# A change to a kernel

A Trainium2 kernel in raw Bass. Each change is traced through the code before it is run; then its result is given, and at the end why.

## The inputs

The reference program's inputs, by name, type and shape:

~~~text
L0_attn_x: float32 [2, 2048, 256]
L0_attn_Wq1: float32 [256, 256]
L0_attn_Wq2: float32 [256, 256]
L0_attn_Wk1: float32 [256, 256]
L0_attn_Wk2: float32 [256, 256]
L0_attn_Wv: float32 [256, 512]
L0_attn_Wo: float32 [512, 256]
L0_attn_lq1: float32 [16, 16]
L0_attn_lk1: float32 [16, 16]
L0_attn_lq2: float32 [16, 16]
L0_attn_lk2: float32 [16, 16]
L0_ffn_w1_w: float32 [1024, 256]
L0_ffn_w1_s: float32 [1024]
L0_ffn_w2_w: float32 [1024, 256]
L0_ffn_w2_s: float32 [1024]
L0_ffn_h1_w: float32 [1024, 1024]
L0_ffn_h1_s: float32 [1024]
L0_ffn_h2_w: float32 [1024, 1024]
L0_ffn_h2_s: float32 [1024]
L0_ffn_w3_w: float32 [256, 1024]
L0_ffn_w3_s: float32 [256]
~~~

## The kernel

This version passes the check below. Parts that the changes do not touch are left out, as marked.

~~~python
import math
from contextlib import ExitStack
import concourse.bass as bass
from concourse import mybir
F32 = mybir.dt.float32
F32R = mybir.dt.float32r
BF16 = mybir.dt.bfloat16
I32 = mybir.dt.int32
ACT = mybir.ActivationFunctionType
ALU = mybir.AluOpType
AXIS = mybir.AxisListType
BATCH, SEQ, EMBED = 2, 2048, 256
HEADS, HEAD_DIM = 16, 16
VALUE_DIM = 2 * HEAD_DIM
HIDDEN = 1024
TOKENS = BATCH * SEQ
PARTS = 128
TILE = 512
SUBS = TILE // PARTS
TILES = TOKENS // TILE
BLOCKS = TOKENS // PARTS
EC = EMBED // PARTS
HC = HIDDEN // PARTS
VC = HEADS * VALUE_DIM // PARTS
KEY_BLOCKS = SEQ // PARTS
QUERY_TILES = SEQ // TILE
# ... lines 27 to 31 left out
SCORE_ROWS = 3 * HEAD_DIM
SHIFT_ROWS = 2
STACK_ROWS = SCORE_ROWS + SHIFT_ROWS
HALF_ROWS = 64
ONES_ROW = 32
KINDS = ("q1", "q2", "k1", "k2")
CHUNK = HIDDEN
FFN_CHUNKS = {"w1t": (0, 2), "w2t": (2, 4), "h1t": (4, 12), "h2t": (12, 20), "w3t": (20, 22)}
CHUNKS = 22
EARLY_CHUNKS = 7
LAYERS = 2 * HC
# ... lines 43 to 48 left out
def layer_kernel(nc, x, xt, wqk, wv, wo, lq1, lk1, lq2, lk2, ffn, scales, s3, out):
    qk_raw = nc.dram_tensor("qk_raw", (2, EMBED, 2, TOKENS), F32, kind="Internal").ap()
# ... lines 51 to 53 left out
    diffs = nc.dram_tensor("diffs", (BLOCKS, PARTS, HEADS, VALUE_DIM), F32, kind="Internal").ap()
    with ExitStack() as ctx:
        def sb(name, shape, dt=F32):
            return ctx.enter_context(nc.sbuf_tensor(name, shape, dt))
        keep = dict(
            scales=sb("scales", [PARTS, 4, HC]), counts=sb("counts", [PARTS, 2 * CHUNKS]), wide_col=sb("wide_col", [PARTS, 2]),
            s3=sb("s3", [PARTS, EMBED]),
            ident=sb("ident", [PARTS, PARTS]), neg_lam=sb("neg_lam", [PARTS, HEADS]),
            bound=sb("bound", [PARTS, 2]), exact=sb("exact", [PARTS, 1], I32), wide=sb("wide", [PARTS, 1], I32),
            low_rows=sb("low_rows", [PARTS, 2]), shift_row=sb("shift_row", [PARTS, 1]), safe_row=sb("safe_row", [PARTS, 1]),
# ... lines 64 to 68 left out
        sems, finish_credits = finish_sems(finish)
        max_sems, max_credits = maximum_sems(finish)
        attn_sems, attn_credits = attention_sems(finish)
        with nc.sbuf_tensor("ffn_f", [PARTS, CHUNKS, CHUNK], F32) as whole_w:
# ... lines 73 to 126 left out
class Room:
# ... lines 128 to 133 left out
    def sb(self, name, shape, dt=F32):
        return self.ctx.enter_context(self.nc.sbuf_tensor(f"{self.phase}_{name}", shape, dt))
    def twins(self, name, shape):
        with self.nc.sbuf_tensor(f"{self.phase}_{name}_raw", shape, F32) as raw:
# ... lines 138 to 148 left out
def project_programs(nc, sem_room, keep, rounded, heads, xt_in, wqk_in, wv_in, lam_in, ffn, ffn_s, qk_raw, values, shift, ones, later_credits):
    scales, s3 = ffn_s
    M_TILES = len(KINDS) * EC
    BANKS = 4
# ... lines 153 to 155 left out
    LAST = TILES - 1
# ... lines 157 to 160 left out
        v_sb = [room.sb(f"v{u}", [PARTS, HEADS, SUBS, VALUE_DIM]) for u in range(2)]
# ... lines 162 to 177 left out
        ident = keep["ident"]
# ... lines 179 to 199 left out
        exp_done = sem_room.sem("exp_done")
# ... lines 201 to 395 left out
                        nc.vector.scalar_tensor_tensor(keep["neg_lam"][:, :], lam_exp[:, 1, :], -LAM_INIT, lam_exp[:, 0, :], ALU.add, ALU.subtract).then_inc(lam_done, 1)
# ... lines 397 to 473 left out
PIECE = TILE
# ... lines 475 to 487 left out
    heads = dict(
        q_raw=[], q=[], k_raw=[], k=[], v=[],
        spare=room.sb("spare", [PARTS, 2, PIECE], F32R),
    )
# ... lines 492 to 496 left out
        raw, stack = room.twins(f"{name}{u}", [PARTS, TOKENS])
# ... lines 498 to 504 left out
MAX_CHUNKS = [(qb, s, c) for qb in range(KEY_BLOCKS) for s in range(2) for c in range(qb // SUBS + 1)]
MAX_BANKS = 4
MAX_CUTS = 3
MAX_STORES = 2 * 16
def maximum_sems(room):
    sems = {name: room.sem(f"max_{name}") for name in
            ("const_done", "loaded", "halved", "scored", "bank_free", "reduced", "row_ready", "transposed", "cut", "stored", "first_loaded", "maximised")}
    credits = [(sems["bank_free"], MAX_BANKS), (sems["scored"], 1), (sems["cut"], MAX_CUTS), (sems["stored"], MAX_STORES), (sems["transposed"], 1)]
    return sems, credits
def maximum_programs(nc, keep, sems, heads, qk_raw, shift, ones, values_copied):
    CHUNKS = MAX_CHUNKS
    NCH = len(CHUNKS)
    BANKS = MAX_BANKS
# ... lines 518 to 522 left out
    const_done, loaded, halved, scored, bank_free, reduced, row_ready, transposed, cut, stored, first_loaded, maximised = (
        sems[name] for name in ("const_done", "loaded", "halved", "scored", "bank_free", "reduced", "row_ready", "transposed", "cut", "stored", "first_loaded", "maximised"))
# ... lines 525 to 575 left out
                    nc.tensor.transpose(t_ps[:, :], row_max[:, :], keep["ident"][:, :]).then_inc(transposed, 1)
# ... lines 577 to 608 left out
PROBS = 4
# ... lines 610 to 612 left out
def split_buffers(nc):
    with Room(nc, "split") as room:
        early = early_buffers(room)
        split = finish_buffers(room, early)
# ... lines 617 to 621 left out
def early_buffers(room):
    def split(name, shape):
        return [room.sb(f"{name}{k}", shape, F32R) for k in range(2)]
    early = dict(normed_t=split("normed_t", [PARTS, VC * PARTS]), heads=room.sb("heads", [PARTS, SUBS, HEADS * VALUE_DIM]),
# ... lines 626 to 629 left out
        early[name] = room.sb(name, [PARTS, SUBS * HEADS])
    early["norm"] = norm_buffers(room, "mid")
    return early
def norm_buffers(room, which):
    return dict(
        stats=room.sb(f"{which}_stats", [PARTS, SUBS, 6]), mean_var=room.sb(f"{which}_mean_var", [PARTS, SUBS, 2]),
        var=room.sb(f"{which}_var", [PARTS, SUBS]), root=room.sb(f"{which}_root", [PARTS, SUBS]),
        quotient=room.sb(f"{which}_quotient", [PARTS, SUBS]), rstd=room.sb(f"{which}_rstd", [PARTS, SUBS]),
# ... lines 638 to 651 stand in the diff
    PAIR_AT = (2, 6, 7, 10)
    STEPS = []
    for t in range(QUERY_TILES):
# ... lines 655 to 657 left out
        STEPS += [(t, blocks) for blocks in order]
    END = [max(k for k, (t, _) in enumerate(STEPS) if t == tile) for tile in range(QUERY_TILES)]
    UNITS = []
    for k, (t, blocks) in enumerate(STEPS):
        UNITS += [(k, [0, 1])] if blocks[0] == SUBS * t + SUBS // 2 else [(k, [0]), (k, [1])]
# ... lines 663 to 669 stand in the diff
    SLOTS = 3
# ... lines 671 to 676 stand in the diff
        t, blocks = STEPS[k]
        offs = [max(0, j - SUBS * t) * PARTS for j in blocks]
        place = TILE - sum(TILE - off for off in offs)
        places = []
        for j, off in zip(blocks, offs):
            places.append((j, off, TILE - off, place))
            place += TILE - off
        return places
    CORNERS = [[place for j, _, _, place in laid(k) if j >= SUBS * STEPS[k][0]] for k in range(len(STEPS))]
    with Room(nc, "attn") as room:
        q_sb, k_sb, v_sb, spare = (heads[name] for name in ("q", "k", "v", "spare"))
# ... lines 688 to 710 stand in the diff
        KNOWN = LAST * D
        WIDE_AT = END[1] + 2
        EARLY = {END[1] + 4: [("turn", 0)], END[1] + 7: [("project", 0)], END[1] + 8: [("turn", 1)], END[1] + 10: [("project", 1)],
# ... lines 714 to 720 stand in the diff
        PIECE_ORDER = [(0, 0), (0, 1), (1, 0), (1, 1), (0, 2), (1, 2), (0, 3), (1, 3)]
        CUT_ORDER = [(name, b * QUERY_TILES + t) for b, t in PIECE_ORDER for name in ("k", "q")]
        CUTS_UP_TO = [2 * (max(n for n, (_, tile) in enumerate(PIECE_ORDER) if tile <= t) + 1) for t in range(QUERY_TILES)]
        BATCH_BEGINS = [2 * min(n for n, (batch, _) in enumerate(PIECE_ORDER) if batch == b) for b in range(BATCH)]
        CUTS = len(CUT_ORDER)
        HALVES = 2 * (CHUNKS - EARLY_CHUNKS)
# ... lines 727 to 732 left out
        def if_wide(eng, wide, name, late, late_all, load):
            with eng.If(wide == 0):
                finish[0][name](eng, late)
            with eng.If(wide != 0):
                late_all()
                eng.drain()
                eng.sem_inc(wide_begun, 1)
                eng.wait_ge(wide_begun, ENGINES)
                load()
                finish[1][name](eng, None)
        def no_part():
            return None
        def load_wide(eng):
# ... lines 746 to 761 stand in the diff
                        sp.wait_ge(compared, n)
                    k, cols = half_chunk(n)
                    sp.dma_start(stage, ffn[k, :, cols]).then_inc(w_loaded, 16)
            def load_whole():
                for k in range(CHUNKS):
                    sp.dma_start(whole_w[:, k, :], ffn[k]).then_inc(wide_loaded, 16)
                sp.wait_ge(wide_loaded, 16 * CHUNKS)
            def late():
                store_rest(LAST)
                sp.wait_ge(stored, STORES + STORES * HEADS)
            def head(h, u, r, first, last):
                if last:
                    sp.wait_ge(probs_free, PROBS + NS * h)
                    sp.dma_start(early["mid"][:, :, :], x.rearrange("b (t s p) e -> (b t) p s e", s=SUBS, p=PARTS)[0]).then_inc(x_in, 16)
                    sp.dma_start(early["wo_raw"][:, :, :], wo.rearrange("(c p) n -> p c n", p=PARTS)).then_inc(wo_in, 16)
# ... lines 777 to 782 stand in the diff
                    load_shift(sp.dma_start, q_raw[1 - u], shift, stacks_loaded[1 - u][0], h + 1, slice(0, TOKENS))
                    for b in range(BATCH):
                        load_stacks(sp.dma_start, q_raw[1 - u], k_raw[1 - u], qk_raw, ones, stacks_loaded[1 - u][b], h + 1, STACK_ROWS, slice(b * SEQ, (b + 1) * SEQ))
                    sp.wait_ge(probs_free, PROBS + NS * h)
                    sp.dma_start(v_sb[1 - u][:, :, :], values[h + 1]).then_inc(values_loaded[1 - u], 16)
# ... lines 788 to 794 stand in the diff
            sp.wait_ge(stored, STORES + STORES * LAST)
            wide = load_wide(sp)
            sp.wait_ge(probs_free, PROBS + NS * HEADS)
            if_wide(sp, wide, "sync", late, late, load_whole)
            sp.wait_ge(out_stored, OUT_STORED)
        def gpsimd_program(pool):
            for h in range(HEADS):
                for k in range(NS):
                    if not CORNERS[k]:
                        continue
                    pool.wait_ge(exp_done, NU * h + LAST_UNIT[k] + 1)
                    pool.sem_inc(mask_begun, 1)
                    for place in CORNERS[k]:
# ... lines 808 to 813 stand in the diff
            if_wide(pool, load_wide(pool), "gpsimd", None, no_part, no_part)
        def scalar_program(act):
            for h in range(HEADS):
                for n, (k, batches) in enumerate(UNITS):
                    start = laid(k)[0][3]
                    width = TILE - start
# ... lines 820 to 826 left out
        def tensor_program(pe, exact):
            def turn_ident(times):
                for _ in range(times):
                    nc.tensor.transpose(sums_ps[1][:, 0:PARTS], keep["ident"][:, :], keep["ident"][:, :])
            def scores(h, u, r, first, n):
                k, batches = UNITS[n]
                t, blocks = STEPS[k]
# ... lines 834 to 850 left out
                for i, b in enumerate(batches):
                    for j, off, width, place in laid(k):
                        col = i * (TILE - start) + place - start
                        for s in range(2):
                            rows = slice(s * HALF_ROWS, s * HALF_ROWS + STACK_ROWS)
                            last = nc.tensor.matmul(s_ps[(NU * h + n) % SLOTS][:, s, col:col + width],
# ... lines 857 to 859 left out
            def weigh(h, u, k):
                t, blocks = STEPS[k]
                sums = sums_ps[t % 2]
                if h == 0 and k == 0:
                    pe.wait_ge(*begun["v0_copied"])
                pe.wait_ge(exp_done, NU * h + LAST_UNIT[k] + 1)
                if CORNERS[k]:
                    pe.wait_ge(masked, MASKS[-1] * h + MASKS[k])
                if blocks[0] == 0:
                    pe.wait_ge(sums_bank_free, NT * h + t + 1)
# ... lines 870 to 886 stand in the diff
                    pe.wait_ge(sums_bank_free, NT * LAST + (2 + 2 if s == 0 else 2 + 3))
                else:
                    pe.wait_ge(early_added, s)
                for c in range(VC):
                    last = nc.tensor.transpose(sums_ps[1 - s // 2][:, c * PARTS:(c + 1) * PARTS], early["heads"][:, s, c * PARTS:(c + 1) * PARTS], keep["ident"][:, :])
                last.then_inc(early_turned, 1)
            def project(s):
# ... lines 894 to 896 left out
                for c in range(VC):
                    for i, (a, b) in enumerate(EARLY_PASSES):
                        last = nc.tensor.matmul(sums_ps[1 - s // 2][:, 0:EMBED], early["normed_t"][a][:, c * PARTS:(c + 1) * PARTS], early["wo"][b][:, c, :],
                                                start=(c == 0 and i == 0), stop=(c == VC - 1 and i == len(EARLY_PASSES) - 1))
                last.then_inc(early_projected, 1)
            def turn_mid(c):
# ... lines 903 to 905 left out
                else:
                    pe.wait_ge(exp_done, NU * HEADS - SLOTS + 1)
                for s in range(SUBS):
                    last = nc.tensor.transpose(MID_BANKS[c][:, s * PARTS:(s + 1) * PARTS], early["mid"][:, s, c * PARTS:(c + 1) * PARTS], keep["ident"][:, :])
                last.then_inc(early_turned, 1)
            def use(h, u, first, k):
                if k < 0:
                    if first:
# ... lines 914 to 923 stand in the diff
            def head(h, u, r, first, last):
                for k in range(NS):
                    for n, (step, _) in enumerate(UNITS):
                        if step == k:
                            scores(h, u, r, first, n)
                    use(h, u, first, k - LAG)
                if last:
                    for k in range(NS - LAG, NS - 1):
                        use(h, u, first, k)
            if exact:
                pe.wait_ge(maximised, 1)
# ... lines 935 to 943 stand in the diff
                    rows = slice(s * HALF_ROWS + ONES_ROW, (s + 1) * HALF_ROWS)
                    both = q_sb[0][rows, :].rearrange("p (b n) -> p b n", b=BATCH)[:, :, bass.ts(t, TILE)]
                    nc.vector.tensor_scalar(both, both.bitcast(F32), keep["shift_add"][rows, 0:1], None, ALU.add).then_inc(shift_added, 1)
            def finish_query_rows():
                nc.vector.scalar_tensor_tensor(keep["query_rows"][:, :], keep["safe_row"][:, :], -1.0, keep["shift_add"][:, :], ALU.mult, ALU.add).then_inc(shift_ready, 1)
                dve.wait_ge(shift_ready, 1)
                nc.vector.tensor_tensor(keep["query_rows"][:, :], keep["query_rows"][:, :], keep["low_rows"][:, 0:1], ALU.add).then_inc(shift_ready, 1)
# ... lines 951 to 960 left out
            def round_half(n):
# ... lines 962 to 965 left out
                nc.vector.scalar_tensor_tensor(stage, rounded[:, k, cols].bitcast(F32), 1.0, stage, ALU.mult, ALU.not_equal,
                                               accum_out=keep["counts"][:, EARLY_CHUNKS + n:EARLY_CHUNKS + n + 1]).then_inc(compared, 1)
            def sum_counts():
                dve.wait_ge(compared, HALVES)
                nc.vector.tensor_reduce(keep["wide_col"][:, 0:1], keep["counts"][:, 0:EARLY_CHUNKS + HALVES], AXIS.X, ALU.add).then_inc(wide_ready, 1)
# ... lines 971 to 1002 stand in the diff
                nc.vector.tensor_scalar(rows[:, :, D - 1], total[:, :], -1.0, None, ALU.mult).then_inc(vec, 1)
# ... lines 1004 to 1023 stand in the diff
                nc.vector.tensor_copy(early["wo"][0][:, :, :], early["wo_raw"][:, :, :]).then_inc(early_wo_high, 1)
                dve.wait_ge(early_wo_high, 1)
                nc.vector.tensor_tensor(early["wo"][1][:, :, :], early["wo_raw"][:, :, :], early["wo"][0][:, :, :].bitcast(F32), ALU.subtract).then_inc(early_wo_low, 1)
            def inverse_root(var, root, quotient, rstd, steps, first):
                nc.vector.tensor_scalar(root[:, :].bitcast(I32), var[:, :].bitcast(I32), 0.5, ROOT_BITS, ALU.mult, ALU.add).then_inc(steps, 1)
                for i in range(ROOT_STEPS):
                    dve.wait_ge(steps, first + 3 * i + 1)
                    nc.vector.reciprocal(quotient[:, :], root[:, :]).then_inc(steps, 1)
                    dve.wait_ge(steps, first + 3 * i + 2)
                    nc.vector.tensor_tensor(quotient[:, :], quotient[:, :], var[:, :], ALU.mult).then_inc(steps, 1)
                    dve.wait_ge(steps, first + 3 * i + 3)
                    nc.vector.scalar_tensor_tensor(root[:, :], quotient[:, :], 4.0 ** i, root[:, :], ALU.mult, ALU.add).then_inc(steps, 1)
                dve.wait_ge(steps, first + 3 * ROOT_STEPS + 1)
                nc.vector.reciprocal(rstd[:, :], root[:, :]).then_inc(steps, 1)
                dve.wait_ge(steps, first + 3 * ROOT_STEPS + 2)
            def early_rstd():
# ... lines 1040 to 1046 stand in the diff
                nc.vector.scalar_tensor_tensor(rows, rows, 2.0 ** ROOT_STEPS * (1.0 - LAM_INIT), rstd, ALU.mult, ALU.mult).then_inc(early_normed, 1)
            def early_split(n, high, low):
                bank = sums_ps[1 - n // 2][:, :] if n < SUBS else MID_BANKS[n - SUBS]
# ... lines 1050 to 1070 left out
            def early_mid_norm():
# ... lines 1072 to 1077 left out
                for s in range(SUBS):
                    nc.vector.tensor_scalar(early["mid"][:, s, :], early["mid"][:, s, :], bufs["mean_var"][:, s, 0:1], bufs["rstd"][:, s:s + 1],
                                            ALU.subtract, ALU.mult).then_inc(early_mid_ready, 1)
            def early_xt(c):
                early_split(SUBS + c, early["xt"][0][:, c, :], early["xt"][1][:, c, :])
# ... lines 1083 to 1104 stand in the diff
                set_wide()
                early_heads(3)
                early_add(3)
                early_mid_stats()
# ... lines 1109 to 1123 stand in the diff
                    begun["wait_placed"](dve, TILES - 1, name)
                    cut_piece(nc, dve, heads[f"{name}_raw"][0][:, bass.ts(TILES - 1, TILE)], heads[name][0][:, bass.ts(TILES - 1, TILE)], spare[:, 0, :],
# ... lines 1126 to 1130 left out
            add_shift(0)
            add_shift(1)
# ... lines 1133 to 1139 stand in the diff
                cut_stacks(h + 1, 1 - h % 2, range(CUTS // 2, CUTS))
                if 2 * h < HALVES:
                    round_half(2 * h)
                tile(h, 3)
# ... lines 1144 to 1150 stand in the diff
    heads_loaded = room.sem("heads_loaded")
    x_loaded = [room.sem(f"x_loaded{u}") for u in range(2)]
# ... lines 1153 to 1165 left out
        vec=room.sem(f"{which}_vec"), aggr_begun=room.sem(f"{which}_aggr_begun"), var_ready=room.sem(f"{which}_var_ready"),
# ... lines 1167 to 1182 left out
    stored = room.sem("stored")
    credits = [(summed, 2), (xt_ready, EC), (gelu_done, LAYERS), (hid_low, LAYERS), (y_free, 2 * SUBS), (stored, 16)]
# ... lines 1185 to 1187 left out
def finish_buffers(room, early):
    split = early is not None
    D = VALUE_DIM
    HALF = SUBS // 2
# ... lines 1192 to 1196 left out
        bufs["heads"] = room.sb("heads", [PARTS, SUBS, HEADS * D])
    bufs["square"] = [room.sb(f"square{n}", [PARTS, HEADS, D]) for n in range(2)]
    bufs["head_var"] = room.sb("head_var", [PARTS, SUBS * HEADS])
# ... lines 1200 to 1215 left out
def finish_programs(nc, keep, sems, bufs, split, weights, attn_sems, x, wo, diffs, out):
# ... lines 1217 to 1219 left out
    D = VALUE_DIM
    HALF = SUBS // 2
# ... lines 1222 to 1227 left out
    diffs_stored, diffs_ahead, early_low = attn_sems["stored"], attn_sems["ahead_stored"], attn_sems["early_low"]
# ... lines 1229 to 1232 left out
     gated_high, gated_low, hid_projected, gelu_done, hid_high, hid_low, y_projected, y_free, stored) = sems
# ... lines 1234 to 1236 left out
    LAST = TILES - 1
# ... lines 1238 to 1269 left out
        def tile(t, u, r, prior, more):
            if more:
                sp.wait_ge(normed_turned, SUBS * t + SUBS)
                load_heads(t + 1)
            if split and not prior:
                late()
            if prior:
                if more:
                    sp.wait_ge(y_added, SUBS * t)
                    load_x(t + 1, 1 - u)
                store(t - 1)
# ... lines 1281 to 1294 left out
        def tile(t, u, r, prior, more):
            if more:
                squares(t + 1)
        all_tiles(pool, lambda: None, tile, lambda: None)
    def tensor_program(pe, late):
        ident = keep["ident"]
        def turn_heads(n, s):
# ... lines 1302 to 1306 left out
            for c in range(VC):
                last = nc.tensor.transpose(turn_ps[s % 2][:, c * PARTS:(c + 1) * PARTS], heads_sb[:, s, c * PARTS:(c + 1) * PARTS], ident[:, :])
            last.then_inc(normed_turned, 1)
        def project(n, s):
# ... lines 1311 to 1313 left out
            for c in range(VC):
                for k, (a, b) in enumerate(PASSES):
                    last = nc.tensor.matmul(y_ps[s // HALF][:, s % HALF, :], normed_t[a][:, c * PARTS:(c + 1) * PARTS], wo_p[b][:, c, :],
                                            start=(c == 0 and k == 0), stop=(c == VC - 1 and k == len(PASSES) - 1))
            last.then_inc(projected, 1)
        def turn_mid(n, u):
            pe.wait_ge(norm_sems["mid"]["ready"], SUBS * n + SUBS)
            for c in range(EC):
                for s in range(SUBS):
                    last = nc.tensor.transpose(turn_ps[c][:, s * PARTS:(s + 1) * PARTS], mid[u][:, s, c * PARTS:(c + 1) * PARTS], ident[:, :])
                last.then_inc(mid_turned, 1)
        def begin():
# ... lines 1326 to 1338 left out
                   (1, 0): [(project, 1), (turn_heads, 3)], (1, 1): [(project, 2)], (1, 2): [(project, 3)]}
        def tile(t, u, r, prior, more):
# ... lines 1341 to 1348 stand in the diff
                    pe.wait_ge(gated, HC * t + m - 1)
                for w, bank in zip(("w1t", "w2t"), pair):
                    for c in range(EC):
                        for k in range(CUTS):
                            last = nc.tensor.matmul(bank[:, :], weights[w][:, c, m * PARTS:(m + 1) * PARTS], xt[k][:, c, :],
                                                    start=(c == 0 and k == 0), stop=(c == EC - 1 and k == CUTS - 1))
                last.then_inc(up_projected, 1)
            for layer, (w, hid, ready, first) in enumerate([("h1t", hid_a, gated_ready, HC * t), ("h2t", hid_b, hid_ready, LAYERS * t + LAYERS)]):
                for m in range(HC):
                    n = layer * HC + m
                    if n < 4:
                        pe.wait_ge(gated, HC * t + HC - 1 + n // 2)
                    else:
                        pe.wait_ge(gelu_done, LAYERS * t + LAYERS + n - 3)
                    for c in range(HC):
                        if m == 0:
                            pe.wait_ge(ready, first + c + 1)
                        for k in range(CUTS):
                            last = nc.tensor.matmul(hid_ps[m % 4][:, :], weights[w][:, c, m * PARTS:(m + 1) * PARTS], hid[k][:, c, :],
                                                    start=(c == 0 and k == 0), stop=(c == HC - 1 and k == CUTS - 1))
                    last.then_inc(hid_projected, 1)
                    if more:
                        for step, s in BETWEEN.get((layer, m), []):
                            step(t + 1, s)
                        if (layer, m) == (1, 6):
                            turn_mid(t + 1, 1 - u)
            for s, chunks in [(0, range(HC - 1)), (1, range(HC - 1)), (0, [HC - 1]), (1, [HC - 1]), (2, range(HC)), (3, range(HC))]:
                if 0 in chunks:
                    pe.wait_ge(y_free, SUBS * t + 2 * SUBS + max(0, s - 1))
                for c in chunks:
                    if s == 0:
                        pe.wait_ge(hid_ready, LAYERS * t + LAYERS + HC + c + 1)
                    for k in range(CUTS):
                        last = nc.tensor.matmul(y_ps[s % 2][:, s // 2, :], hid_a[k][:, c, s * PARTS:(s + 1) * PARTS], weights["w3t"][:, c, :],
                                                start=(c == 0 and k == 0), stop=(c == HC - 1 and k == CUTS - 1))
                if HC - 1 in chunks:
                    last.then_inc(y_projected, 1)
# ... lines 1386 to 1423 left out
        def tile(t, u, r, prior, more):
            for m in range(HC + 1):
                n = HC * t + m
                if m < HC:
                    act.wait_ge(up_projected, n + 1)
                    if m >= 2:
                        act.wait_ge(gated, n - 1)
                    nc.scalar.activation(gate[m % 2][:, :], hid_ps[2 * (m % 2)][:, :], ACT.Silu, scale=keep["s1"][:, m:m + 1]).then_inc(gate_ready, 1)
                if m > 0 and split:
                    act.wait_ge(gated, n)
                    nc.scalar.copy(hid_a[0][:, m - 1, :], whole[(m - 1) % 2][:, :]).then_inc(gated_high, 1)
            for layer, (hid, s) in enumerate([(hid_b, "hs1"), (hid_a, "hs2")]):
                for m in range(HC):
                    n = layer * HC + m
                    act.wait_ge(hid_projected, LAYERS * t + n + 1)
                    if split:
                        if n < 2:
                            act.wait_ge(gated_low, HC * t + HC - 1 + n)
                        else:
                            act.wait_ge(hid_low, LAYERS * t + LAYERS + n - 1)
                    gelu = whole[m % 2][:, :] if split else hid[0][:, m, :]
                    nc.scalar.activation(gelu, hid_ps[m % 4][:, :], ACT.Gelu, scale=keep[s][:, m:m + 1]).then_inc(gelu_done, 1)
                    if split:
                        act.wait_ge(gelu_done, LAYERS * t + LAYERS + n + 1)
                        nc.scalar.copy(hid[0][:, m, :], whole[m % 2][:, :]).then_inc(hid_high, 1)
                    if (layer, m) == (0, 2):
                        if more:
                            head_root_of(t + 1)
                        if prior:
                            norm_root_of("y", t - 1)
                    if more:
                        if (layer, m) in BETWEEN:
                            copy_heads(t + 1, BETWEEN[layer, m])
                        if (layer, m) == (1, 4):
                            norm_root_of("mid", t + 1)
            if more:
                high_xt(t + 1)
        all_tiles(act, begin, tile, last_roots)
    def vector_program(dve, late):
# ... lines 1463 to 1492 left out
            dve.wait_ge(sems["vec"], v0 + SUBS)
# ... lines 1494 to 1496 left out
            dve.wait_ge(sems["vec"], v0 + 2 * SUBS)
# ... lines 1498 to 1503 left out
            nc.vector.reciprocal(quotient[:, :], root[:, :]).then_inc(sems["vec"], 1)
            dve.wait_ge(sems["vec"], v0 + 1)
            nc.vector.tensor_tensor(quotient[:, :], quotient[:, :], bufs["var"][:, :], ALU.mult).then_inc(sems["vec"], 1)
            dve.wait_ge(sems["vec"], v0 + 2)
            nc.vector.tensor_tensor(quotient[:, :], quotient[:, :], root[:, :], ALU.add).then_inc(sems["vec"], 1)
            dve.wait_ge(sems["vec"], v0 + 3)
            nc.vector.tensor_scalar(quotient[:, :], quotient[:, :], 0.5, None, ALU.mult).then_inc(sems["vec"], 1)
            dve.wait_ge(sems["vec"], v0 + 4)
            nc.vector.reciprocal(bufs["rstd"][:, :], quotient[:, :]).then_inc(sems["vec"], 1)
            dve.wait_ge(sems["vec"], v0 + 5)
# ... lines 1514 to 1539 left out
            dve.wait_ge(sems["vec"], v0 + HALF)
            for s in range(HALF * half, HALF * (half + 1)):
                nc.vector.bn_aggr(bufs["mean_var"][:, s, :], bufs["stats"][:, s, :]).then_inc(sems["vec"], 1)
            dve.wait_ge(sems["vec"], v0 + 2 * HALF)
# ... lines 1544 to 1550 left out
            nc.vector.reciprocal(quotient[:, cols], root[:, cols]).then_inc(sems["vec"], 1)
            dve.wait_ge(sems["vec"], v0 + 1)
            nc.vector.tensor_tensor(quotient[:, cols], quotient[:, cols], bufs["var"][:, cols], ALU.mult).then_inc(sems["vec"], 1)
            dve.wait_ge(sems["vec"], v0 + 2)
            nc.vector.tensor_tensor(quotient[:, cols], quotient[:, cols], root[:, cols], ALU.add).then_inc(sems["vec"], 1)
            dve.wait_ge(sems["vec"], v0 + 3)
            nc.vector.tensor_scalar(quotient[:, cols], quotient[:, cols], 0.5, None, ALU.mult).then_inc(sems["vec"], 1)
            dve.wait_ge(sems["vec"], v0 + 4)
            nc.vector.reciprocal(bufs["rstd"][:, cols], quotient[:, cols]).then_inc(sems["vec"], 1)
            dve.wait_ge(sems["vec"], v0 + 5)
# ... lines 1561 to 1563 left out
        def begin():
# ... lines 1565 to 1567 left out
                                   (mid_sems["vec"], 2 * SUBS + 5), (mid_sems["aggr_begun"], 1), (mid_sems["var_ready"], 1), (mid_sems["ready"], SUBS)])
# ... lines 1569 to 1573 left out
            mid_stats(0, 0)
            norm_apply("mid", 0, mid[0])
# ... lines 1576 to 1583 stand in the diff
                        if m < 2:
                            dve.wait_ge(hid_low, LAYERS * t + LAYERS)
# ... lines 1586 to 1588 left out
                    nc.vector.scalar_tensor_tensor(product, hid_ps[2 * (m % 2) + 1][:, :], keep["s2"][:, m:m + 1], gate[m % 2][:, :],
                                                   ALU.mult, ALU.mult).then_inc(gated, 1)
                if m > 0 and split:
                    dve.wait_ge(gated_high, n)
# ... lines 1593 to 1599 stand in the diff
                        dve.wait_ge(diffs_ahead, DIFFS_AHEAD)
                        dve.wait_ge(diffs_stored, DIFFS_STORED)
# ... lines 1602 to 1630 left out
        def end():
# ... lines 1632 to 1634 left out
    return dict(sync=sync_program, gpsimd=gpsimd_program, tensor=tensor_program, scalar=scalar_program, vector=vector_program,
                stored=(stored, 16 + 16 * (TILES + 1)))
# ... lines 1637 to 1645 left out
        turned = rows_first(np.asarray(inputs[f"L0_ffn_{name}_w"]).T).reshape(PARTS, -1, CHUNK)
# ... lines 1647 to 1669 left out
~~~

## The check

Each version is built for the chip and then run in the instruction-level simulator with its race detector on. The run must end, and the outputs must be finite and agree with the reference within bounds. A version can fail by a data race, a semaphore race, a deadlock, NaN or inf, wrong values, a read of memory that it has not written, or a refusal by the build. The simulator fills memory that was never written with NaN and refuses most reads of bytes that still belong to an earlier tile.

## Change 1, to the kernel above

~~~diff
--- before.py
+++ after.py
@@ -638,14 +638,14 @@
     )
 def attention_sems(room):
     sems = {name: room.sem(f"attn_{name}") for name in
-            ("scored", "exp_done", "mask_begun", "masked", "probs_free", "sums_copied", "turned", "sums_bank_free", "vec", "diff_ready", "stored",
+            ("scored", "exp_done", "mask_begun", "masked", "probs_free", "sums_bank_free", "vec", "diff_ready", "stored",
              "shift_ready", "shift_added", "cut_high", "cut_done", "w_loaded", "w_rounded", "compared", "wide_ready", "wide_reduced",
-             "head_squared", "head_summed", "x_in", "wo_in", "heads_in", "heads_whole", "early_wo_high", "early_wo_low", "early_var_ready",
+             "known_squared", "known_summed", "last_squared", "last_summed", "first_stored", "x_in", "wo_in", "heads_in", "heads_whole", "early_wo_high", "early_wo_low", "early_var_ready",
              "early_vec", "early_normed", "early_turned", "early_high", "early_low", "early_projected", "early_added", "early_mid_vec", "early_mid_var_ready",
              "early_mid_ready", "wide_set", "wide_begun", "wide_loaded", "ahead_stored")}
     sems["values_loaded"] = [room.sem(f"attn_values_loaded{u}") for u in range(2)]
     sems["stacks_loaded"] = [[room.sem(f"attn_stacks_loaded{u}{b}") for b in range(BATCH)] for u in range(2)]
-    credits = [(sems["probs_free"], PROBS), (sems["sums_bank_free"], 2), (sems["turned"], 1), (sems["stored"], 16 * BATCH)]
+    credits = [(sems["probs_free"], PROBS), (sems["sums_bank_free"], 2), (sems["known_summed"], 1), (sems["stored"], 16 * BATCH)]
     return sems, credits
 def attention_programs(nc, begun, maximised, keep, sems, heads, early, qk_raw, shift, ones, values, ffn, rounded, whole_w, x, wo, diffs, finish):
     SINGLE_AT = (1, 1, 1, 11)
@@ -663,7 +663,6 @@
     NU = len(UNITS)
     LAST_UNIT = [max(n for n, (step, _) in enumerate(UNITS) if step == k) for k in range(len(STEPS))]
     LAG = 3
-    TURN_LAG = 2
     MASKS = [sum(j >= SUBS * t for t, blocks in STEPS[:k + 1] for j in blocks) for k in range(len(STEPS))]
     NS = len(STEPS)
     NT = QUERY_TILES
@@ -671,6 +670,9 @@
     FILLED_UNITS = 4
     FILL_TURNS = 3
     D = VALUE_DIM
+    HALF_TILE = TILE // 2
+    GROUPS = TILE // (2 * D)
+    ROWS = BATCH * D
     VEC = 5
     LAST = HEADS - 1
     def laid(k):
@@ -688,23 +690,23 @@
         q_raw, k_raw = heads["q_raw"], heads["k_raw"]
         stage = spare[:, 1, :].bitcast(F32)
         probs = [room.sb(f"probs{n}", [PARTS, BATCH, 2, TILE]) for n in range(PROBS)]
-        sums_sb = room.sb("sums_sb", [PARTS, TILE])
-        raw = room.sb("raw", [PARTS, SUBS * BATCH, 2, D])
-        recip = room.sb("recip", [PARTS, SUBS * BATCH, 2])
-        total = room.sb("total", [PARTS, SUBS * BATCH])
-        diff = room.sb("diff", [PARTS, KEY_BLOCKS * BATCH, D])
+        raw = room.sb("raw", [PARTS, 2, GROUPS, D])
+        recip = room.sb("recip", [PARTS, 2, GROUPS])
+        total = room.sb("total", [PARTS, GROUPS])
+        diff = room.sb("diff", [PARTS, NT * GROUPS, D])
         head_square = room.sb("head_square", [PARTS, SUBS, D])
+        known_square = room.sb("known_square", [PARTS, LAST, D])
         head_var = room.sb("head_var", [PARTS, SUBS * HEADS])
         s_ps = [room.ps(f"s_ps{n}", [PARTS, 2, TILE]) for n in range(SLOTS)]
         sums_ps = [room.ps(f"sums_ps{n}", [PARTS, TILE]) for n in range(2)]
-        (scored, exp_done, mask_begun, masked, probs_free, sums_copied, turned, sums_bank_free, vec, diff_ready, stored,
+        (scored, exp_done, mask_begun, masked, probs_free, sums_bank_free, vec, diff_ready, stored,
          shift_ready, shift_added, cut_high, cut_done, w_loaded, w_rounded, compared, wide_ready, wide_reduced, stacks_loaded, values_loaded) = (sems[name] for name in (
-             "scored", "exp_done", "mask_begun", "masked", "probs_free", "sums_copied", "turned", "sums_bank_free", "vec", "diff_ready", "stored",
+             "scored", "exp_done", "mask_begun", "masked", "probs_free", "sums_bank_free", "vec", "diff_ready", "stored",
              "shift_ready", "shift_added", "cut_high", "cut_done", "w_loaded", "w_rounded", "compared", "wide_ready", "wide_reduced",
              "stacks_loaded", "values_loaded"))
-        (head_squared, head_summed, x_in, wo_in, heads_in, heads_whole, early_wo_high, early_wo_low, early_var_ready, early_vec, early_normed,
+        (known_squared, known_summed, last_squared, last_summed, first_stored, x_in, wo_in, heads_in, heads_whole, early_wo_high, early_wo_low, early_var_ready, early_vec, early_normed,
          early_turned, early_high, early_low, early_projected, early_added, early_mid_vec, early_mid_var_ready, early_mid_ready, wide_set, wide_begun, wide_loaded) = (sems[name] for name in (
-             "head_squared", "head_summed", "x_in", "wo_in", "heads_in", "heads_whole", "early_wo_high", "early_wo_low", "early_var_ready", "early_vec", "early_normed",
+             "known_squared", "known_summed", "last_squared", "last_summed", "first_stored", "x_in", "wo_in", "heads_in", "heads_whole", "early_wo_high", "early_wo_low", "early_var_ready", "early_vec", "early_normed",
              "early_turned", "early_high", "early_low", "early_projected", "early_added", "early_mid_vec", "early_mid_var_ready", "early_mid_ready", "wide_set", "wide_begun", "wide_loaded"))
         ahead_stored = sems["ahead_stored"]
         STORES = 16 * BATCH
@@ -714,7 +716,8 @@
                  END[2] + 3: [("turn", 2)], END[2] + 5: [("project", 2)], END[2] + 6: [("turn", 3)], END[2] + 8: [("project", 3)],
                  END[2] + 12: [("mid", 0), ("mid", 1)]}
         MID_BANKS = [sums_ps[0][:, :], s_ps[(NU * HEADS - SLOTS) % SLOTS][:, 0, :]]
-        LAST_ROWS = SUBS * (NT - 1)
+        LAST_GROUPS = GROUPS * (NT - 1)
+        SQUARES_AT = END[1]
         ENGINES = 5
         out_stored, OUT_STORED = finish[0]["stored"]
         TAIL = 2
@@ -746,16 +749,20 @@
             eng.wait_ge(wide_set, 1)
             return eng.value_load(keep["wide"][0:1, 0:1])
         def sync_program(sp):
-            def store_rows(h, rows, done):
+            def store_rows(h, b, begin, end, done):
+                to = diffs[b * KEY_BLOCKS:(b + 1) * KEY_BLOCKS, :, h, :].rearrange("k (g p) n -> p (k g) n", p=ROWS)
+                sp.dma_start(to[:, begin:end, :], diff[b * ROWS:(b + 1) * ROWS, begin:end, :]).then_inc(done, 16)
+            def store_first(h):
+                sp.wait_ge(diff_ready, NT * h + 1)
+                store_rows(h, 0, 0, GROUPS, first_stored)
+            def store_ahead(h, last):
+                sp.wait_ge(diff_ready, NT * h + NT - 1)
                 for b in range(BATCH):
-                    sp.dma_start(diffs[b * KEY_BLOCKS + rows.start:b * KEY_BLOCKS + rows.stop, :, h, :].rearrange("k p n -> p k n"),
-                                 diff[:, :, :].rearrange("p (k b) n -> p k b n", b=BATCH)[:, rows, b, :]).then_inc(done, 16)
-            def store_ahead(h):
-                sp.wait_ge(diff_ready, NT * h + NT - 1)
-                store_rows(h, slice(0, LAST_ROWS), ahead_stored)
+                    store_rows(h, b, GROUPS if last and b == 0 else 0, LAST_GROUPS, ahead_stored)
             def store_rest(h):
                 sp.wait_ge(diff_ready, NT * h + NT)
-                store_rows(h, slice(LAST_ROWS, KEY_BLOCKS), stored)
+                for b in range(BATCH):
+                    store_rows(h, b, LAST_GROUPS, NT * GROUPS, stored)
             def load_half(n):
                 if n < HALVES:
                     if n > 0:
@@ -777,6 +784,9 @@
                     store_rest(h - 1)
                     sp.wait_ge(ahead_stored, STORES * LAST)
                     sp.dma_start(early["heads"][:, :, 0:KNOWN], diffs[0:SUBS].rearrange("s p h d -> p s (h d)")[:, :, 0:KNOWN]).then_inc(heads_in, 16)
+                    store_first(h)
+                    sp.wait_ge(first_stored, 16)
+                    sp.dma_start(early["heads"][:, :, KNOWN:KNOWN + D], diffs[0:SUBS].rearrange("s p h d -> p s (h d)")[:, :, KNOWN:KNOWN + D]).then_inc(heads_whole, 16)
                 else:
                     if not first:
                         sp.wait_ge(scored, NU * h)
@@ -788,7 +798,7 @@
                     if not first:
                         store_rest(h - 1)
                 load_half(2 * h)
-                store_ahead(h)
+                store_ahead(h, last)
                 load_half(2 * h + 1)
             all_heads(head)
             sp.wait_ge(ahead_stored, STORES * HEADS)
@@ -808,6 +818,12 @@
                         corner = probs[k % PROBS][:, :, :, place:place + PARTS].rearrange("p b s n -> p (b s) n")
                         pool.affine_select(out=corner, in_=corner, compare_op=ALU.is_ge, fill=0.0, base=0,
                                            pattern=[[0, 2 * BATCH], [1, PARTS]], channel_multiplier=-1).then_inc(masked, 1)
+                    if h == LAST and k == SQUARES_AT:
+                        pool.wait_ge(heads_in, 16)
+                        for s in range(SUBS):
+                            pool.wait_ge(known_summed, s + 1)
+                            known = early["heads"][:, s, 0:KNOWN].rearrange("p (h d) -> p h d", d=D)
+                            pool.tensor_tensor(known_square[:, :, :], known, known, ALU.mult).then_inc(known_squared, 1)
                     if h == LAST and k == WIDE_AT:
                         pool.wait_ge(wide_ready, 1)
                         pool.partition_all_reduce(keep["wide_col"][:, 1:2], keep["wide_col"][:, 0:1], PARTS, bass.bass_isa.ReduceOp.max).then_inc(wide_reduced, 1)
@@ -870,17 +886,14 @@
                     if h == LAST and t == NT - 1:
                         pe.wait_ge(early_added, SUBS // 2)
                 for j, off, width, place in laid(k):
-                    for b in range(BATCH):
-                        for s in range(2):
-                            c = 2 * b + s
-                            last = nc.tensor.matmul(sums[c * D:(c + 1) * D, off:TILE], v_sb[u][:, b * KEY_BLOCKS + j, :], probs[k % PROBS][:, b, s, place:place + width],
-                                                    start=(j == 0), stop=(k == END[t] and j == blocks[-1]))
+                    for s in range(2):
+                        for b in range(BATCH):
+                            alternate = probs[k % PROBS][:, b, s, place:place + width].rearrange("p (g r n) -> p g r n", r=2, n=D)
+                            for r in range(2):
+                                c = 2 * b + r
+                                last = nc.tensor.matmul(sums[c * D:(c + 1) * D, s * HALF_TILE + off // 2:(s + 1) * HALF_TILE], v_sb[u][:, b * KEY_BLOCKS + j, :],
+                                                        alternate[:, :, r, :], start=(j == 0 and s == 0), stop=(k == END[t] and j == blocks[-1] and s == 1))
                 last.then_inc(probs_free, 1)
-            def turn(h, t):
-                pe.wait_ge(sums_copied, NT * h + t + 1)
-                for i in range(SUBS):
-                    last = nc.tensor.transpose(sums_ps[t % 2][:, i * PARTS:(i + 1) * PARTS], sums_sb[:, i * PARTS:(i + 1) * PARTS], keep["ident"][:, :])
-                last.then_inc(turned, 1)
             def turn_heads(s):
                 pe.wait_ge(early_normed, s + 1)
                 if s in (0, SUBS // 2):
@@ -914,10 +927,6 @@
                         return
                     h, u, k = h - 1, 1 - u, k + NS
                 weigh(h, u, k)
-                if k - TURN_LAG in END:
-                    turn(h, END.index(k - TURN_LAG))
-                elif k - TURN_LAG + NS in END and not first:
-                    turn(h - 1, END.index(k - TURN_LAG + NS))
                 if h == LAST:
                     for what, n in EARLY.get(k, []):
                         {"turn": turn_heads, "project": project, "mid": turn_mid}[what](n)
@@ -935,9 +944,7 @@
             all_heads(head)
             wide = load_wide(pe)
             use(LAST, LAST % 2, False, NS - 1)
-            def late():
-                turn(LAST, NT - 1)
-            if_wide(pe, wide, "tensor", late, late, lambda: pe.wait_ge(wide_loaded, 16 * CHUNKS))
+            if_wide(pe, wide, "tensor", None, no_part, lambda: pe.wait_ge(wide_loaded, 16 * CHUNKS))
         def vector_program(dve, exact):
             def add_shift(t):
                 for s in range(2):
@@ -971,32 +978,26 @@
             def set_wide():
                 dve.wait_ge(wide_reduced, 1)
                 nc.vector.tensor_scalar(keep["wide"][:, :], keep["wide_col"][:, 1:2], 0.0, None, ALU.is_gt).then_inc(wide_set, 1)
-            def copy_sums(h, t):
-                n = NT * h + t
+            def take_sums(h, t):
                 dve.wait_ge(probs_free, PROBS + NS * h + END[t] + 1)
-                dve.wait_ge(turned, n + 1)
-                nc.vector.tensor_copy(sums_sb[:, :], sums_ps[t % 2][:, :]).then_inc(sums_copied, 1)
-            def take_turned(h, t):
-                n = NT * h + t
-                dve.wait_ge(turned, n + 2)
-                nc.vector.tensor_copy(raw[:, :, :, :].rearrange("p k s d -> p (k s d)"), sums_ps[t % 2][:, :]).then_inc(sums_bank_free, 1)
+                nc.vector.transpose(raw[:, :, :, :].rearrange("p s g d -> p (s g d)"), sums_ps[t % 2][:, :]).then_inc(sums_bank_free, 1)
             def finish_tile(h, t):
                 n = NT * h + t
                 v0 = VEC * n
-                rows = diff[:, SUBS * BATCH * t:SUBS * BATCH * (t + 1), :]
-                sums = raw[:, :, :, :].rearrange("p k s d -> p (k s) d")
+                rows = diff[:, GROUPS * t:GROUPS * (t + 1), :]
+                sums = raw[:, :, :, :].rearrange("p s g d -> p (s g) d")
                 dve.wait_ge(sums_bank_free, 2 + n + 1)
                 nc.vector.reciprocal(recip[:, :, :], raw[:, :, :, D - 1]).then_inc(vec, 1)
                 dve.wait_ge(vec, v0 + 1)
                 nc.vector.tensor_tensor(sums[:, :, 0:D - 1], sums[:, :, 0:D - 1],
-                                        recip[:, :, :].rearrange("p k s -> p (k s)").unsqueeze(2).to_broadcast([PARTS, 2 * SUBS * BATCH, D - 1]), ALU.mult).then_inc(vec, 1)
+                                        recip[:, :, :].rearrange("p s g -> p (s g)").unsqueeze(2).to_broadcast([PARTS, 2 * GROUPS, D - 1]), ALU.mult).then_inc(vec, 1)
                 dve.wait_ge(vec, v0 + 2)
                 if t < NT - 1:
                     if h > 0:
                         dve.wait_ge(ahead_stored, STORES * h)
                 else:
                     dve.wait_ge(stored, STORES * h + STORES)
-                nc.vector.scalar_tensor_tensor(rows[:, :, 0:D - 1], raw[:, :, 1, 0:D - 1], keep["neg_lam"][:, bass.ts(h, 1)], raw[:, :, 0, 0:D - 1], ALU.mult, ALU.add).then_inc(vec, 1)
+                nc.vector.scalar_tensor_tensor(rows[:, :, 0:D - 1], raw[:, 1, :, 0:D - 1], keep["neg_lam"][:, bass.ts(h, 1)], raw[:, 0, :, 0:D - 1], ALU.mult, ALU.add).then_inc(vec, 1)
                 dve.wait_ge(vec, v0 + 3)
                 nc.vector.tensor_reduce(total[:, :], rows[:, :, 0:D - 1], AXIS.X, ALU.add).then_inc(vec, 1)
                 dve.wait_ge(vec, v0 + 4)
@@ -1004,20 +1005,19 @@
                 dve.wait_ge(vec, v0 + 5)
                 dve.sem_inc(diff_ready, 1)
             def tile(h, t):
-                copy_sums(h, t)
-                take_turned(h, t)
+                take_sums(h, t)
                 finish_tile(h, t)
-            def early_rows():
-                return diff[:, 0:SUBS * BATCH:BATCH, :]
-            def square_heads(h):
-                if h > 0:
-                    dve.wait_ge(head_summed, h)
-                nc.vector.tensor_tensor(head_square[:, :, :], early_rows(), early_rows(), ALU.mult).then_inc(head_squared, 1)
-                dve.wait_ge(head_squared, h + 1)
-                nc.vector.tensor_reduce(head_var[:, :].rearrange("p (s h) -> p s h", h=HEADS)[:, :, h], head_square[:, :, :], AXIS.X, ALU.add).then_inc(head_summed, 1)
+            def sum_known(s):
+                dve.wait_ge(known_squared, s + 1)
+                nc.vector.tensor_reduce(head_var[:, :].rearrange("p (s h) -> p s h", h=HEADS)[:, s, 0:LAST], known_square[:, :, :], AXIS.X, ALU.add).then_inc(known_summed, 1)
             def early_var():
-                nc.vector.tensor_copy(early["heads"][:, :, KNOWN:KNOWN + D], early_rows()).then_inc(heads_whole, 1)
-                dve.wait_ge(head_summed, HEADS)
+                dve.wait_ge(heads_whole, 16)
+                newest = early["heads"][:, :, KNOWN:KNOWN + D]
+                nc.vector.tensor_tensor(head_square[:, :, :], newest, newest, ALU.mult).then_inc(last_squared, 1)
+                dve.wait_ge(last_squared, 1)
+                nc.vector.tensor_reduce(head_var[:, :].rearrange("p (s h) -> p s h", h=HEADS)[:, :, LAST], head_square[:, :, :], AXIS.X, ALU.add).then_inc(last_summed, 1)
+                dve.wait_ge(known_summed, 1 + SUBS)
+                dve.wait_ge(last_summed, 1)
                 nc.vector.tensor_scalar(head_var[:, :], head_var[:, :], 1.0 / D, LN_EPS, ALU.mult, ALU.add).then_inc(early_var_ready, 1)
             def early_wo():
                 dve.wait_ge(wo_in, 16)
@@ -1040,7 +1040,6 @@
                 dve.wait_ge(early_var_ready, 1)
                 inverse_root(head_var, early["head_root"], early["head_quotient"], early["head_rstd"], early_vec, 0)
                 dve.wait_ge(heads_in, 16)
-                dve.wait_ge(heads_whole, 1)
             def early_norm(s):
                 rows = early["heads"][:, s, :].rearrange("p (h d) -> p h d", d=D)
                 rstd = early["head_rstd"][:, s * HEADS:(s + 1) * HEADS].unsqueeze(2).to_broadcast([PARTS, HEADS, D])
@@ -1083,22 +1082,20 @@
             def last_head(h):
                 sum_counts()
                 tile(h, 0)
-                square_heads(h)
+                early_wo()
+                for s in range(SUBS):
+                    sum_known(s)
                 early_var()
-                early_wo()
-                copy_sums(h, 1)
                 early_rstd()
                 early_norm(0)
                 early_norm(1)
-                take_turned(h, 1)
-                finish_tile(h, 1)
+                tile(h, 1)
                 early_norm(2)
                 early_norm(3)
                 for s in range(2):
                     early_heads(s)
                     early_add(s)
-                copy_sums(h, 2)
-                take_turned(h, 2)
+                take_sums(h, 2)
                 early_heads(2)
                 finish_tile(h, 2)
                 early_add(2)
@@ -1109,15 +1106,9 @@
                 early_mid_norm()
                 early_xt(0)
                 early_xt(1)
-                copy_sums(h, 3)
-            def late(part):
-                if part == 0:
-                    take_turned(LAST, NT - 1)
-                else:
-                    finish_tile(LAST, NT - 1)
-            def late_all():
-                late(0)
-                late(1)
+                take_sums(h, NT - 1)
+            def late():
+                finish_tile(LAST, NT - 1)
             def rest_of_first():
                 add_shift(2)
                 for i, name in enumerate(("q", "k")):
@@ -1133,7 +1124,6 @@
             rest_of_first()
             for h in range(LAST):
                 tile(h, 0)
-                square_heads(h)
                 tile(h, 1)
                 cut_stacks(h + 1, 1 - h % 2, range(0, CUTS // 2))
                 tile(h, 2)
@@ -1144,7 +1134,7 @@
                 if 2 * h + 1 < HALVES:
                     round_half(2 * h + 1)
             last_head(LAST)
-            if_wide(dve, load_wide(dve), "vector", late, late_all, no_part)
+            if_wide(dve, load_wide(dve), "vector", late, late, no_part)
     return dict(sync=sync_program, gpsimd=gpsimd_program, tensor=tensor_program, scalar=scalar_program, vector=vector_program)
 def finish_sems(room):
     wo_loaded = room.sem("wo_loaded")
@@ -1341,8 +1331,6 @@
             pe.wait_ge(xt_ready, EC * t + 2 * EC)
             for m in range(HC):
                 pair = hid_ps[2 * (m % 2):2 * (m % 2) + 2]
-                if split and not prior and m == 2:
-                    late()
                 if m < 2:
                     pe.wait_ge(gelu_done, LAYERS * t + LAYERS - 2 + 2 * m)
                 else:
@@ -1576,8 +1564,6 @@
         def tile(t, u, r, prior, more):
             for m in range(HC + 1):
                 n = HC * t + m
-                if split and not prior and m == 2:
-                    late(0)
                 if m < HC:
                     dve.wait_ge(gate_ready, n + 1)
                     if split:
@@ -1593,7 +1579,7 @@
                     nc.vector.tensor_tensor(hid_a[1][:, m - 1, :], whole[(m - 1) % 2][:, :], hid_a[0][:, m - 1, :].bitcast(F32),
                                             ALU.subtract).then_inc(gated_low, 1)
             if split and not prior:
-                late(1)
+                late()
             for layer, hid in enumerate((hid_b, hid_a)):
                 for m in range(HC):
                     if split and not prior and (layer, m) == (0, 5):
~~~

### Trace

1. Inventory, in diff order.
- Semaphores: `sums_copied`, `turned`, `head_squared`, `head_summed` go. `known_squared`, `known_summed` (credit 1), `last_squared`, `last_summed`, `first_stored` come.
- `TURN_LAG` goes. `HALF_TILE`=256, `GROUPS`=512/64=8, `ROWS`=64 come.
- SBUF: `sums_sb` goes, `known_square` [128,15,32] comes, `raw`, `recip`, `total`, `diff` get a new layout.
- `LAST_GROUPS`=24, `SQUARES_AT`=END[1].
- Sync: stores by batch half of `diff`, new `store_first`, a load of the last head's columns signalling `heads_whole`.
- Pool: four squares after the masks of step END[1] in the last head.
- PE: weigh matmuls split by s, b, r; `turn` and its late call go.
- DVE: `take_sums` is one transpose from PSUM; `sum_known`, new `early_var`; `last_head` reordered; `late` has one part, in the finish phase too.

2. Matmul shapes. `alternate` views `width` columns as (g, 2, 32). For off=0, width=512: g=8, so [:, :, r, :] has 256 elements; the output is columns s*256 to (s+1)*256, 256 wide. For off=128: width 384, g=6, 192 elements against 256-64=192. For off=384: 64 against 256-192=64. The operand pattern is two free dims, steps 64 and 1; the output is flat with the same element count. Nothing printed shows whether the builder compares ranks, so this stays a small unknown.

3. Does s=1 accumulate on stale sums, since start needs `s == 0`? Output c=2b+r fills quadrant c. At j=0 the order is s outermost, so each quadrant first gets start=True on columns 0..255. The Trainium skill (PSUM) says such a matmul clears the bits of the whole 2 KiB bank in the written quadrants. Then s=1, start=False, finds clear bits in columns 256..511 and overwrites. No later start falls in the same tile. Block 0 has off=0, so both halves are wholly written. Had each s started its own half, the first half's bits would be lost; that is avoided.

4. Layout after `nc.vector.transpose(raw, sums_ps)`. Each 32×32 block is transposed in place, as the skill describes for VectorE. Partition 32c+n, block s*8+g, element d receives sums[32c+d, s*256+g*32+n]. That matches raw[p, s, g, d], with p=64b+32r+n and query g*64+32r+n = g*64+(p mod 64). Output is fp32 in SBUF, one PSUM input. The denominator stays d=31, read by `raw[:, :, :, D - 1]`. The difference uses raw[:,1] times neg_lam plus raw[:,0], both [128,8,31], and rows are [128,8,31]. The skill gives no dtype limit for this transpose.

5. Storage address. `"k (g p) n -> p (k g) n", p=ROWS`: 128=2*64, so (k g) runs 0..31, query = 64*(kg)+p. `diff` index 8t+g gives query 512t+64g+p. It matches for t=0 and for t=3 (24..31). Source partitions b*64..b*64+63 match step 4. k and g merge, since k's stride is two g strides.

6. DMA counts. Ahead: two DMAs of 16 per head, 32=STORES, also in the last head where batch 0 starts at 8. The total 512 meets `STORES * HEADS`. Rest: two per head; with the credit of 32, the late wait 32+512 is met. Does skipping batch 0, groups 0..7, leave diffs unwritten? `store_first` writes exactly those, and sync waits `first_stored` 16 before continuing, so a later load on sync in the wide branch follows it.

7. `diff` reuse. `finish_tile(h, t<3)` waits ahead_stored 32h; t=3 waits stored 32h+32. At h=15 tile 0 waits 480, met only by heads 0..14, because head 15's ahead stores need diff_ready 63. Nothing rewrites groups 0..7 after `store_first`.

8. PSUM handshake. `take_sums` waits probs_free through END[t]; matmuls complete in order. sums_bank_free becomes 2+n+1 after tile n. PE at tile n waits n+1, so tile n-2 is taken. `turn_heads(0)` waits 60+4=64, which is tile 1 taken (n=61, 2+62); it writes sums_ps[1], tile 1's bank. `turn_heads(2)` waits 65, tile 2 taken, bank 0. DVE performs `early_norm(0)` and (1) before `tile(h, 1)`, and PE waits for both, so no cycle. `raw` is overwritten only after finish_tile passed vec v0+5, beyond all its reads.

9. Pool squares: is END[1] reached past `if not CORNERS[k]: continue`? Order-building lines are left out. NS is 3+7+11+15=36 if each tile has one pair; PAIR_AT[1]=6 then is the last of seven steps, END[1]=9, whose blocks 6 and 7 are diagonal. WIDE_AT=11 falls on tile 2's index 1, which matches SINGLE_AT=1 being a diagonal block. The printed constants support the corner.

10. Square chain. s=0 needs known_summed 1 (the credit), s=1 needs 2 after `sum_known(0)`, s=3 needs 4. DVE waits known_squared 1..4 and finally known_summed 5. `known_square` has one writer at a time, and its previous reader is awaited. Shapes: [128,15,32] reduces to head_var[:, s, 0:15]; the last head fills [:, :, 15] from [128,4,32]. All 64 variances are written.

11. Does this deadlock? Sync in head 15 waits for head 14's weighs, starts x and wo loads, stores head 14's rest (diff_ready 60, DVE's tile 3 precedes last_head), loads heads_in, then waits diff_ready 61. DVE reaches 61 from `tile(h, 0)`, whose wait on weigh(2) needs no square. `early_wo` needs wo_in, already issued. Pool at step 9 needs its exp, which needs the probs slot freed by weigh(5); besides their exps and Pool's masks, which Pool issues before the squares, tile 1's weighs need only head 14's last take. Then heads_in and DVE release the squares. Pool's later masks wait behind that, on their own exps and, past `WIDE_AT`, on `wide_ready`.

12. early["heads"]. Pool reads columns 0..479 after heads_in 16. The second DMA writes 480..511, disjoint, and reads diffs after first_stored 16, as the skill requires for a DMA reading another's result. `early_var` waits heads_whole 16, so the removed `wait_ge(heads_whole, 1)` in early_rstd is covered. `early_norm` overwrites heads after known_summed 5, hence after Pool's reads.

13. Finish phase. The removed PE late took away a write and a sums_copied wait. DVE now reads sums_ps[1] in `take_sums(h, NT - 1)` before any finish instruction, earlier than the old read at m==2, so any reuse ordered behind later DVE work is still ordered. `late()` now takes no argument at the DVE call; PE gets None with its printed call removed. In the wide branch, late runs `finish_tile` before finish[1].

14. Space: minus 2048 for sums_sb, plus 15*32*4=1920; raw stays 2048, diff 4096. It shrinks.

15. Weighing. The riskiest new access is the transpose of the sums bank together with the single start per quadrant; `start=(j == 0 and s == 0)` with s outside b and r closes the latter, and the probs_free wait the former. Residual doubts are the builder's rank rules and the unseen step order, which would first show as a build refusal or a hang. A pass is forecast.

Verdict before the run: it passes the check (chance of passing: 82 in 100).

### Result

The version passed the check. It also gave the right result on a Trainium2 chip.

## Why change 1 passed

A near version deadlocked:

~~~text
DeadlockException: Deadlock detected!
simulate(): machine quiescent with 47 timeline(s) still parked — deadlock:
  core 0 I-16642: parked on SemWait { wait: SyncWait { sync_type: semaphore, id: 156, ant_name: Some("finish_attn_masked"), wait_mode: sem_ge_imm, wait_value: Some(249), wait_reg: None }, receive_overhead_ns: 29 }
  core 0 I-1755: parked on SemWait { wait: SyncWait { sync_type: semaphore, id: 172, ant_name: Some("finish_attn_known_summed"), wait_mode: sem_ge_imm, wait_value: Some(4), wait_reg: None }, receive_overhead_ns: 35 }
[cut]
~~~

From that version to this one:

~~~diff
--- before.py
+++ after.py
@@ -718,5 +718,5 @@
         MID_BANKS = [sums_ps[0][:, :], s_ps[(NU * HEADS - SLOTS) % SLOTS][:, 0, :]]
         LAST_GROUPS = GROUPS * (NT - 1)
-        SQUARES_AT = (3, 5, 7, 9)
+        SQUARES_AT = END[1]
         ENGINES = 5
         out_stored, OUT_STORED = finish[0]["stored"]
@@ -819,11 +819,10 @@
                         pool.affine_select(out=corner, in_=corner, compare_op=ALU.is_ge, fill=0.0, base=0,
                                            pattern=[[0, 2 * BATCH], [1, PARTS]], channel_multiplier=-1).then_inc(masked, 1)
-                    if h == LAST and k in SQUARES_AT:
-                        s = SQUARES_AT.index(k)
-                        if s == 0:
-                            pool.wait_ge(heads_in, 16)
-                        pool.wait_ge(known_summed, s + 1)
-                        known = early["heads"][:, s, 0:KNOWN].rearrange("p (h d) -> p h d", d=D)
-                        pool.tensor_tensor(known_square[:, :, :], known, known, ALU.mult).then_inc(known_squared, 1)
+                    if h == LAST and k == SQUARES_AT:
+                        pool.wait_ge(heads_in, 16)
+                        for s in range(SUBS):
+                            pool.wait_ge(known_summed, s + 1)
+                            known = early["heads"][:, s, 0:KNOWN].rearrange("p (h d) -> p h d", d=D)
+                            pool.tensor_tensor(known_square[:, :, :], known, known, ALU.mult).then_inc(known_squared, 1)
                     if h == LAST and k == WIDE_AT:
                         pool.wait_ge(wide_ready, 1)
~~~

The weakest place is where Pool squares the known heads. Pool's step loop holds `if not CORNERS[k]:` and `continue`, so anything keyed to a step runs only if that step has a diagonal block. `SQUARES_AT = END[1]` names step 9, likely the pair of blocks 5 and 7, and one visit issues all four squares. Each waits `known_summed, s + 1`: the credit meets 1, and `sum_known` supplies 2, 3 and 4.

The near version spread them over `(3, 5, 7, 9)`. Step 3 likely holds block 0 of tile 1. Steps without a corner skip their square. The message fits: `known_summed` wait 4 is `s + 1` for s=3, the square at step 9. Had step 3, step 5 or both been skipped but not step 7, Pool would have parked on a smaller value at the next one reached, so step 7 was among those skipped; likely all three were. DVE then waits for a `known_squared` that never comes, and Pool waits for DVE. The `masked` wait of 249 is 16·15+9: tiles 0 and 1 give 8 masks, so PE likely wants tile 2's first mask, behind the parked Pool. The rule comes from the code; the message confirms it.

The trace in hindsight. The forecast was right. Step 9 decided it: it asked whether END[1] is reached past `if not CORNERS[k]: continue`, the very fault of the near version. Steps 10 and 11 closed the rest of that chain. One detail of step 9 is very likely false: it names blocks 6 and 7 as the pair of step 9. `UNITS` puts both batches of a step that begins with block `SUBS * t + SUBS // 2` into one unit, and blocks 6 and 7 are 384 columns wide together, so two batches would need 768 of the 512 columns of `s_ps`. Block 6 therefore stands alone with 256 columns, and the pair is likely blocks 5 and 7, which fill 512. Both are diagonal, so the conclusion that step 9 has a corner holds. Recounted: 36 steps, END[1]=9, known_summed 1 to 5, sums_bank_free 64 and 65, stores 512 and 544, 1920 bytes against 2048. Step 9 rested on the left-out step order, inferred from `PAIR_AT`, `SINGLE_AT` and `WIDE_AT`. The result settles the doubt of step 2 about operand ranks, the transpose's legality in step 4, and whether step END[1] has a corner; it does not show the rest of the step order. The right result on the chip agrees with the single start per quadrant in step 3.

To carry over. When work with a semaphore handshake is attached to chosen iterations of a loop, check that every chosen iteration gets past the loop's earlier `continue`, and that the number of increments issued equals the number the other engine awaits.
